# A change to a kernel

A Trainium2 kernel in Tile for eight cores. Each change is traced through the code before it is run; then its result is given, and at the end why.

## The inputs

From the reference program:

~~~python
kernel_name = 'mk_cond_seq_d2_seqx_r2_dd6e07'
~~~

The reference program's inputs, by name, type and shape, before any split over the cores:

~~~text
x: bfloat16 [8, 1024, 512]
cond_2048: bfloat16 [8, 1024]
mask_BxS_ff1: bfloat16 [8, 1024]
L0_cond_norm_w: bfloat16 [512]
L0_cond_norm_b: bfloat16 [512]
L0_cond_q_w: bfloat16 [512, 512]
L0_cond_q_b: bfloat16 [512]
L0_cond_k_w: bfloat16 [512, 512]
L0_cond_k_b: bfloat16 [512]
L0_cond_v_w: bfloat16 [512, 512]
L0_cond_v_b: bfloat16 [512]
L0_cond_emb_w: bfloat16 [1024, 1024]
L0_cond_emb_b: bfloat16 [1024]
L0_cond_sb_norm_w: bfloat16 [512]
L0_cond_sb_norm_b: bfloat16 [512]
L0_cond_out_w: bfloat16 [512, 512]
L0_cond_out_b: bfloat16 [512]
L1_cond_ln_g: bfloat16 [512]
L1_cond_ln_b: bfloat16 [512]
L1_cond_ada_w: bfloat16 [1536, 1024]
L1_cond_ada_b: bfloat16 [1536]
L1_cond_in_proj_w: bfloat16 [2048, 512]
L1_cond_conv_w: bfloat16 [1024, 4]
L1_cond_conv_b: bfloat16 [1024]
L1_cond_x_proj_w: bfloat16 [96, 1024]
L1_cond_dt_proj_w: bfloat16 [1024, 64]
L1_cond_dt_proj_b: bfloat16 [1024]
L1_cond_A_log: bfloat16 [1024, 16]
L1_cond_D_param: bfloat16 [1024]
L1_cond_out_proj_w: bfloat16 [512, 1024]
~~~

## The kernel

This version passes the check below. Parts that the changes do not touch are left out, as marked.

~~~python
import concourse.bass as bass
import concourse.tile as tile
from concourse import mybir
BF = mybir.dt.bfloat16
F32 = mybir.dt.float32
I32 = mybir.dt.int32
ALU = mybir.AluOpType
ACTF = mybir.ActivationFunctionType
AX = mybir.AxisListType
T = 1024
D = 512
H = 16
DI = 1024
N = 16
TB = 256
NB = T // TB
NS = TB // 128
NG = 4
SAFE = 3600.0
BIG = 1.0e36
DA_LEAD = 3
CB = 5
EV = 2
def input_shard_spec():
    ax = ("core_a", "core_b", "hbm")
    return {
        "x": (ax, None, None),
        "cond_2048": (ax, None),
        "mask_BxS_ff1": (ax, None),
    }
def kernel(tc, ins, outs):
    nc = tc.nc
    out_d = outs[0]
    V, S, G, PE, SY = nc.vector, nc.scalar, nc.gpsimd, nc.tensor, nc.sync
    from contextlib import ExitStack
    with ExitStack() as es:
        cp = es.enter_context(tc.sbuf_pool(name="const", bufs=1))
        at = es.enter_context(tc.sbuf_pool(name="attn", bufs=2))
        pS = es.enter_context(tc.tile_pool(name="pS", bufs=2, space=bass.MemoryType.PSUM))
        pB = es.enter_context(tc.tile_pool(name="pB", bufs=2, space=bass.MemoryType.PSUM))
        pY = es.enter_context(tc.tile_pool(name="pY", bufs=1, space=bass.MemoryType.PSUM))
        pG = es.enter_context(tc.tile_pool(name="pG", bufs=2, space=bass.MemoryType.PSUM))
        dr = es.enter_context(tc.tile_pool(name="dram", bufs=2, space=bass.MemoryType.DRAM))
        def gen(shape, dt, name):
            return pG.tile(shape, dt, name=name, tag="gen")
        rot = [0]
        def gen0(shape, dt, name):
            pool, tag = ((pG, "gen"), (pS, "S"), (pB, "b"))[rot[0] % 3]
            rot[0] += 1
            return pool.tile(shape, dt, name=name, tag=tag)
        def gen1(shape, dt, name):
            pool, tag = ((pG, "gen"), (pB, "b"))[rot[0] % 2]
            rot[0] += 1
            return pool.tile(shape, dt, name=name, tag=tag)
        def run(g):
            for _ in g:
                pass
        su_cm = tc.sbuf_pool(name="start", bufs=2)
        su = su_cm.__enter__()
        wk = su
        xs = su.tile([128, 8, D], BF, name="xs", bufs=1)
# ... lines 62 to 64 left out
        vrow = su.tile([128, 2, 128], BF, name="vrow", bufs=1)
# ... lines 66 to 82 left out
        wk_ = su.tile([128, 4, D], BF, name="wk_", bufs=1)
        SY.dma_start(out=wk_[:], in_=ins["L0_cond_k_w"].rearrange("(k p) e -> p k e", p=128))
        wq_ = su.tile([128, 4, D], BF, name="wq_", bufs=1)
        S.dma_start(out=wq_[:], in_=ins["L0_cond_q_w"].rearrange("(k p) e -> p k e", p=128))
        mrow = su.tile([128, T], BF, name="mrow", bufs=1)
        S.dma_start(out=mrow[:], in_=ins["mask_BxS_ff1"].rearrange("b t -> (b t)").partition_broadcast(128))
        wv = su.tile([128, 4, D], BF, name="wv", bufs=1)
        SY.dma_start(out=wv[:], in_=ins["L0_cond_v_w"].rearrange("(k p) e -> p k e", p=128))
        ident = cp.tile([128, 128], BF, name="ident")
        V.memset(ident[:], 1.0)
        G.affine_select(out=ident[:], in_=ident[:], pattern=[[1, 128]], base=0, channel_multiplier=-1,
                        compare_op=ALU.is_equal, fill=0.0)
        sel = cp.tile([128, TB], BF, name="sel")
        V.memset(sel[:], 0.0)
        V.memset(sel[0:1, :], 1.0)
        vbrow = su.tile([128, D], BF, name="vbrow", bufs=1)
        V.memset(vbrow[:], 0.0)
        SY.dma_start(out=vbrow[0:1, :], in_=ins["L0_cond_v_b"].rearrange("(o e) -> o e", o=1))
        NR1 = ld_rows(1, [("cond_2048", 8), ("L0_cond_sb_norm_w", 4), ("L0_cond_sb_norm_b", 4), ("L0_cond_emb_b", 8),
                          ("L1_cond_ln_g", 4), ("L1_cond_ln_b", 4), ("L1_cond_ada_b", 12), ("L1_cond_D_param", 8)])
        embw = su.tile([128, 8, DI], BF, name="embw", bufs=1)
# ... lines 104 to 106 left out
        wo = cp.tile([128, 4, D], BF, name="wo")
        SY.dma_start(out=wo[:], in_=ins["L0_cond_out_w"].rearrange("(k p) e -> p k e", p=128))
        obrow = cp.tile([128, D], BF, name="obrow")
        V.memset(obrow[:], 0.0)
        SY.dma_start(out=obrow[0:1, :], in_=ins["L0_cond_out_b"].rearrange("(o e) -> o e", o=1))
        cbrow = cp.tile([128, DI], BF, name="cbrow")
        G.memset(cbrow[:], 0.0)
        SY.dma_start(out=cbrow[0:1, :], in_=ins["L1_cond_conv_b"].rearrange("(o e) -> o e", o=1))
        cw = cp.tile([128, 8, 4], BF, name="cw")
        SY.dma_start(out=cw[:], in_=ins["L1_cond_conv_w"].rearrange("(e p) k -> p e k", p=128))
        al = cp.tile([128, 8, N], BF, name="al")
        SY.dma_start(out=al[:], in_=ins["L1_cond_A_log"].rearrange("(e p) n -> p e n", p=128))
        cbc = su.tile([128, DI], BF, name="cbc", bufs=1)
        SY.dma_start(out=cbc[:], in_=ins["cond_2048"].rearrange("b t -> (b t)").partition_broadcast(128))
        kT = cp.tile([98, 6, T], BF, name="kT")
        qT = cp.tile([96, 6, T], BF, name="qT")
        qz = cp.tile([98, H, TB], BF, name="qz")
# ... lines 124 to 129 left out
        def rstd_of(var_ap, n, name):
            v = at.tile([128, 8], F32, name=name + "_v", tag="rs_v")
            y = at.tile([128, 8], F32, name=name + "_y", tag="rs_y", bufs=4)
            t = at.tile([128, 8], F32, name=name + "_t", tag="rs_t")
            V.tensor_scalar(v[:, :n], var_ap, 1e-5, None, ALU.add)
            V.tensor_scalar(y[:, :n].bitcast(I32), v[:, :n].bitcast(I32), 1, None, ALU.arith_shift_right)
            V.tensor_scalar(y[:, :n].bitcast(I32), y[:, :n].bitcast(I32), -1.0, float(0x5F3759DF), ALU.mult, ALU.add)
            for _ in range(3):
                V.tensor_tensor(t[:, :n], y[:, :n], y[:, :n], ALU.mult)
                V.scalar_tensor_tensor(t[:, :n], t[:, :n], -0.5, v[:, :n], ALU.mult, ALU.mult)
                V.scalar_tensor_tensor(y[:, :n], t[:, :n], 1.5, y[:, :n], ALU.add, ALU.mult)
            return y
        st = su.tile([128, 8, 6], F32, name="st0", bufs=1)
        mv0 = su.tile([128, 8, 2], F32, name="mv0", bufs=1)
        xh = su.tile([128, 8, D], BF, name="xh", bufs=1)
        xT = su.tile([128, 4, T], BF, name="xT", bufs=1)
# ... lines 146 to 153 left out
        vc = cp.tile([128, 2, 52], F32, name="vc")
        def vec_group(grp, n):
            vps = gen0([128, 128], BF, "vps")
            PE.transpose(vps[:], vrow[:, grp, :], ident[:])
            V.tensor_copy(vc[:, grp, 0:n], vps[:, 0:n])
        def vec(k):
            g, a, n = rows[k]
            return vc[:, g, a:a + n]
# ... lines 162 to 174 left out
        czs = su.tile([16, T], BF, name="czs", bufs=1)
        V.memset(czs[:], 0.0)
        cz = dr.tile([16, T], BF, name="cz", tag="cz", bufs=1)
        SY.dma_start(out=cz[:], in_=czs[:])
        kb, qb = vec("L0_cond_k_b"), vec("L0_cond_q_b")
        blk3 = su.tile([96, 3], BF, name="blk3", bufs=1)
# ... lines 181 to 183 left out
        def qk_proj(t, half):
            m = 96 if t < 5 else 32
            for w, o, which in ((wk_, kT, 0), (wq_, qT, 1)):
                ps = gen0([96, 512], F32, "qkp")
                for k in range(4):
                    PE.matmul(ps[0:m, :], w[:, k, 96 * t:96 * t + m], xT[:, k, 512 * half:512 * half + 512],
                              start=(k == 0), stop=(k == 3))
                dst = o[0:m, t, 512 * half:512 * half + 512]
                if which == 0:
                    S.activation(dst, ps[0:m, :], ACTF.Identity, bias=kb[0:m, t:t + 1])
                else:
                    V.tensor_scalar(dst, ps[0:m, :], qb[0:m, t:t + 1], None, ALU.add)
        va = cp.tile([128, 8, H, 33], BF, name="va")
        def v_proj(s):
            ps = gen0([128, 512], F32, "vp")
            for k in range(4):
                PE.matmul(ps[:], xT[:, k, 128 * s:128 * s + 128], wv[:, k, :], start=(k == 0), stop=False)
            PE.matmul(ps[:], sel[:, 0:128], vbrow[:], start=False, stop=True)
            src = ps[:].rearrange("p (h c) -> p h c", c=32)
            if s % 2 == 0:
                V.tensor_scalar(va[:, s, :, 0:32], src, mv_[:, s:s + 1], None, ALU.mult)
            else:
                S.activation(va[:, s, :, 0:32], src, ACTF.Copy, scale=mv_[:, s:s + 1])
            G.tensor_copy(va[:, s, :, 32:33], mw[:, s:s + 1].unsqueeze(2).broadcast_to((128, H, 1)))
        sqp = pY.tile([128, 2, 6, 8, 3], F32, name="sqp", tag="yps")
        def norms(t):
            for w, o in ((0, qT), (1, kT)):
                sq = su.tile([96, T], BF, name="sq", tag="sq", bufs=3)
                if w == 0:
                    V.tensor_tensor(sq[:], o[0:96, t, :], o[0:96, t, :], ALU.mult)
                else:
                    S.activation(sq[:], o[0:96, t, :], ACTF.Square)
                for s in range(8):
                    PE.matmul(sqp[:, w, t, s, :], sq[:, 128 * s:128 * s + 128], blk3[:],
                              start=(t == 0 and w == 0 and s == 0), stop=True, skip_group_check=True)
# ... lines 219 to 223 left out
        mx = su.tile([128, 2], BF, name="mx", bufs=1)
        mxf = su.tile([128, 2], F32, name="mxf", bufs=1)
# ... lines 226 to 230 left out
        mxa = su.tile([1, 2], F32, name="mxa", bufs=1)
        V.reduce_max(mxa[:], mxp[:], AX.X)
        flag = su.tile([1, 1], F32, name="flag", bufs=1)
        V.tensor_tensor(flag[:], mxa[:, 0:1], mxa[:, 1:2], ALU.mult)
        flagi = su.tile([1, 1], I32, name="flagi", bufs=1)
        V.tensor_scalar(flag[:], flag[:], SAFE, None, ALU.is_le)
        V.tensor_scalar(flagi[:], flag[:], -1.0, 1.0, ALU.mult, ALU.add)
        mmax = cp.tile([128, 1], F32, name="mmax")
        V.reduce_max(mmax[:], mrow[:], AX.X)
        mw = cp.tile([128, 8], F32, name="mw")
        V.tensor_scalar(mw[:], vec("mask_BxS_ff1"), mmax[:], 1.0e6, ALU.subtract, ALU.mult)
        S.activation(mw[:], mw[:], ACTF.Exp)
        mv_ = cp.tile([128, 8], F32, name="mv_")
# ... lines 244 to 247 left out
        cb_ = cp.tile([128, 8], BF, name="cb_")
        cth = cp.tile([128, 8], F32, name="cth")
        chalf = cp.tile([128, 8], F32, name="chalf")
        ev = cp.tile([128, 8], F32, name="ev")
        s0 = {}
        def affine(name, wv_, bv_, sc, sh, half):
            a = cp.tile([128, 4], F32, name=name + "a")
            b = cp.tile([128, 4], F32, name=name + "b")
            t1 = cp.tile([128, 4], F32, name=name + "t")
            V.tensor_scalar(t1[:], sc, 1.0, None, ALU.add)
            V.tensor_tensor(a[:], wv_, t1[:], ALU.mult)
            V.tensor_tensor(b[:], bv_, t1[:], ALU.mult)
            V.tensor_tensor(b[:], b[:], sh, ALU.add)
            if half:
                V.tensor_scalar(a[:], a[:], 0.5, None, ALU.mult)
                V.tensor_scalar(b[:], b[:], 0.5, None, ALU.mult)
            return a, b
        cwf = cp.tile([128, 8, 4], F32, name="cwf")
        V.tensor_scalar(cwf[:], cw[:], 0.5, None, ALU.mult)
        cdg = cp.tile([128, 8, 4, 128], BF, name="cdg")
        ddg = cp.tile([128, 8, 128], BF, name="ddg")
        dpar = vec("L1_cond_D_param")
        for e in range(8):
            for k in range(4):
                G.tensor_scalar(cdg[:, e, k, :], ident[:], cwf[:, e, k:k + 1], 1.0, ALU.mult, ALU.mult)
            G.tensor_scalar(ddg[:, e, :], ident[:], dpar[:, e:e + 1], 1.0, ALU.mult, ALU.mult)
        nA = cp.tile([128, 8, N], F32, name="nA")
        S.activation(nA[:], al[:], ACTF.Exp)
        V.tensor_scalar(nA[:], nA[:], -1.0, None, ALU.mult)
        hl = cp.tile([128, 8, N], F32, name="hl")
        halo = cp.tile([128, 8, 3], BF, name="halo")
        G.memset(halo[:], 0.0)
        ybuf = {}
        nt_of = (6, 5, 5)
        def fill_q(t0):
            for a in range(3):
                V.tensor_copy(qz[32 * a:32 * a + 32, a:a + 3 * nt_of[a] - 2:3, :],
                              qT[32 * a:32 * a + 32, 0:nt_of[a], t0:t0 + TB])
        HG = 7
        def attn_prep(i):
            ybuf[i] = at.tile([128, NS, D], BF, name=f"y{i}", tag="y", bufs=2)
            fill_q(i * TB)
            SY.dma_start(out=qz[96:97, :, :], in_=cz[:, i * TB:i * TB + TB].rearrange("(o h) t -> o h t", o=1))
        cur = {}
        def attn_unit(i, h, mg):
            hh = h % HG
            nh = min(HG, H - (h - hh))
            sp = pS.tile([128, 2, TB], F32, name="sps", tag="S")
            for g in range(2):
                m = 2 * mg + g
                PE.matmul(sp[:, g, :], kT[:, h // 3, 128 * m:128 * m + 128], qz[:, h, :], start=True, stop=True)
            yield
            pe = at.tile([128, 2, TB], BF, name="pexp", tag="pexp", bufs=4)
            S.activation(pe[:], sp[:], ACTF.Exp)
            yield
            if hh == 0 and mg == 0:
                cur["ps"] = pY.tile([128, NS, HG, 33], F32, name="yps", tag="yps")
            yp = cur["ps"]
            for g in range(2):
                m = 2 * mg + g
                for s in range(NS):
                    PE.matmul(yp[:, s, hh, :], pe[:, g, 128 * s:128 * s + 128], va[:, m, h, :],
                              start=(hh == 0 and m == 0 and s == 0), stop=(m == 7), skip_group_check=True)
            if hh == nh - 1 and mg == 3:
                h0 = h - hh
                y = ybuf[i]
                rd = at.tile([128, NS, HG], F32, name="rden", tag="rden")
                V.reciprocal(rd[:, :, 0:nh], yp[:, :, 0:nh, 32])
                for s in range(NS):
                    V.tensor_tensor(y[:, s, 32 * h0:32 * (h0 + nh)].rearrange("p (h c) -> p h c", c=32),
                                    yp[:, s, 0:nh, 0:32], rd[:, s, 0:nh].unsqueeze(2).broadcast_to((128, nh, 32)),
                                    ALU.mult)
        def attn_list(i):
            return [(i, h, mg) for h in range(H) for mg in range(4)]
        fv = nc.values_load(flagi[0:1, 0:1], min_val=0, max_val=1)
        with tc.If(fv > 0):
            mb = su.tile([1, T], F32, name="mb", bufs=1)
            V.tensor_scalar(mb[:], mrow[0:1, :], mmax[0:1, :], 1.0e6, ALU.subtract, ALU.mult)
            mbb = su.tile([1, T], BF, name="mbb", bufs=1)
# ... lines 327 to 333 left out
            cm = su.tile([128, 8, 16], F32, name="cm", bufs=1)
            for i in range(NB):
                fill_q(i * TB)
                SY.dma_start(out=qz[96:97, :, :], in_=cz[:, i * TB:i * TB + TB].rearrange("(o h) t -> o h t", o=1))
                for s in range(NS):
                    for h in range(H):
                        m2 = su.tile([128, 2], F32, name="m2", tag="m2")
                        for half in range(2):
                            sp = gen([128, 512], F32, "smx")
                            PE.matmul(sp[:], qz[:, h, 128 * s:128 * s + 128], kT[:, h // 3, 512 * half:512 * half + 512],
                                      start=True, stop=True)
                            V.reduce_max(m2[:, half:half + 1], sp[:], AX.X)
                        V.tensor_tensor(cm[:, NS * i + s, h:h + 1], m2[:, 0:1], m2[:, 1:2], ALU.max)
            cmb = su.tile([128, 8, 16], BF, name="cmb", bufs=1)
            V.tensor_scalar(cmb[:], cm[:], -1.0, None, ALU.mult)
            for s in range(8):
                ct = gen([16, 128], BF, "ctp")
                PE.transpose(ct[:], cmb[:, s, :], ident[:])
                V.tensor_copy(czs[:, 128 * s:128 * s + 128], ct[:])
            SY.dma_start(out=cz[:], in_=czs[:])
        wip = cp.tile([128, 4, 2 * DI], BF, name="wip")
        wxp = cp.tile([128, 8, 96], BF, name="wxp")
        wdt = cp.tile([128, 8, 128], BF, name="wdt")
        wop = cp.tile([128, 8, D], BF, name="wop")
        adv = cp.tile([128, 12], F32, name="adv")
        ctb = su.tile([128, DI], BF, name="ctb", bufs=1)
        def p_cond():
            V.tensor_scalar(chalf[:], vec("cond_2048"), 0.5, None, ALU.mult)
            S.activation(cth[:], chalf[:], ACTF.Tanh)
            V.scalar_tensor_tensor(cb_[:], cth[:], 1.0, chalf[:], ALU.add, ALU.mult)
            S.activation(ctb[:], cbc[:], ACTF.Tanh, scale=0.5)
            V.scalar_tensor_tensor(ctb[:], ctb[:], 1.0, cbc[:], ALU.add, ALU.mult)
        def p_emb():
            eps_ = gen1([128, 8], F32, "embps")
            for e in range(8):
                for k in range(8):
                    PE.matmul(eps_[:, e:e + 1], embw[:, k, 128 * e:128 * e + 128], cb_[:, k:k + 1],
                              start=(k == 0), stop=(k == 7))
            V.tensor_tensor(ev[:], eps_[:], vec("L0_cond_emb_b"), ALU.add)
            s0["ab"] = affine("s0", vec("L0_cond_sb_norm_w"), vec("L0_cond_sb_norm_b"), ev[:, 0:4], ev[:, 4:8], True)
        aws = {}
        def p_ada_ld(c):
            aw = su.tile([128, 2, DI], BF, name="aw", tag="aw", bufs=3)
            SY.dma_start(out=aw[:], in_=ins["L1_cond_ada_w"][256 * c:256 * c + 256, :].rearrange("(j p) c -> p j c", p=128))
            aws[c] = aw
        def p_ada(c, j):
            if j == 0:
                p_ada_ld(c)
            junk = su.tile([128, DI], BF, name="junk", bufs=1, tag="junk")
            e = 2 * c + j
            V.scalar_tensor_tensor(junk[:], aws[c][:, j, :], 0.5, ctb[:], ALU.mult, ALU.mult, accum_out=adv[:, e:e + 1])
            if e == 11:
                V.tensor_tensor(adv[:], adv[:], vec("L1_cond_ada_b"), ALU.add)
                s0["ab1"] = affine("s1", vec("L1_cond_ln_g"), vec("L1_cond_ln_b"), adv[:, 4:8], adv[:, 0:4], False)
        ipns = {}
        def p_wip(e):
            if e % 4 == 0:
                ipn = su.tile([128, 4, D], BF, name="ipn", tag="ipn", bufs=3)
                SY.dma_start(out=ipn[:], in_=ins["L1_cond_in_proj_w"][128 * e:128 * e + 512, :].rearrange(
                    "(j p) d -> p j d", p=128))
                ipns["t"] = ipn
            pt = gen1([128, 4, 128], BF, "wtp")
            for k in range(4):
                PE.transpose(pt[:, k, :], ipns["t"][:, e % 4, 128 * k:128 * k + 128], ident[:])
            dst = wip[:, :, 128 * e:128 * e + 128]
            V.tensor_scalar(dst, pt[:], 1.0 if e < 8 else 0.5, None, ALU.mult)
        def p_small():
            nt = su.tile([96, DI], BF, name="xpn", bufs=1)
            SY.dma_start(out=nt[:], in_=ins["L1_cond_x_proj_w"][:, :])
            pt = gen1([128, 8, 96], BF, "wtp2")
            for e in range(8):
                PE.transpose(pt[:, e, :], nt[:, 128 * e:128 * e + 128], ident[0:96, 0:96])
            V.tensor_copy(wxp[:], pt[:])
            nt = su.tile([128, 8, 128], BF, name="dtn", bufs=1)
            G.memset(nt[:].rearrange("p e r -> p (e r)"), 0.0)
            SY.dma_start(out=nt[:, :, 0:64], in_=ins["L1_cond_dt_proj_w"].rearrange("(e p) r -> p e r", p=128))
            SY.dma_start(out=nt[:, :, 96:97], in_=ins["L1_cond_dt_proj_b"].rearrange("(e p o) -> p e o", p=128, o=1))
            pt = gen1([128, 8, 128], BF, "wtp3")
            for e in range(8):
                PE.transpose(pt[:, e, :], nt[:, e, :], ident[:])
            V.tensor_copy(wdt[:], pt[:])
            V.tensor_scalar(cbrow[:], cbrow[:], 0.5, None, ALU.mult)
        def p_wop(j):
            opn = su.tile([128, DI], BF, name="opn", tag="opn")
            SY.dma_start(out=opn[:], in_=ins["L1_cond_out_proj_w"][128 * j:128 * j + 128, :])
            V.tensor_scalar(opn[:], opn[:], adv[:, 8 + j:9 + j], None, ALU.mult)
            pt = gen1([128, 8, 128], BF, "wtp4")
            for e in range(8):
                PE.transpose(pt[:, e, :], opn[:, 128 * e:128 * e + 128], ident[:])
            V.tensor_copy(wop[:, :, 128 * j:128 * j + 128], pt[:])
        prep = [p_cond, p_emb]
        prep += [lambda c=c, j=j: p_ada(c, j) for c in range(6) for j in range(2)]
        prep += [lambda e=e: p_wip(e) for e in range(16)]
        prep += [p_small]
        prep += [lambda j=j: p_wop(j) for j in range(4)]
        attn_prep(0)
        units = attn_list(0)
        done = 0
        for k, a in enumerate(units):
            for _ in attn_unit(*a):
                pass
            want = len(prep) * (k + 1) // len(units)
            while done < want:
                prep[done]()
                done += 1
        s0a, s0b = s0["ab"]
        s1a, s1b = s0["ab1"]
        B = {}
        su_cm.__exit__(None, None, None)
        wk = es.enter_context(tc.sbuf_pool(name="late", bufs=2, reuse_waits="tile"))
        def layer_norm(src, name):
            stt = wk.tile([128, NS, 6], F32, name="st", tag="st")
            mv = wk.tile([128, NS, 2], F32, name="mv", tag="mv")
            for s in range(NS):
                V.bn_stats(stt[:, s, :], src[:, s, :])
                V.bn_aggr(mv[:, s, :], stt[:, s, :])
            rs = rstd_of(mv[:, :, 1], NS, name)
            yn = wk.tile([128, NS, D], BF, name="yn", tag="yn", bufs=1)
            for s in range(NS):
                V.tensor_scalar(yn[:, s, :], src[:, s, :], mv[:, s, 0:1], rs[:, s:s + 1], ALU.subtract, ALU.mult)
            return yn
        def together(gens):
            live = list(gens)
            while live:
                for g in list(live):
                    try:
                        next(g)
                    except StopIteration:
                        live.remove(g)
                if live:
                    yield
        def staggered(gens, gap):
            todo, live, n = list(gens), [], 0
            while todo or live:
                for g in list(live):
                    try:
                        next(g)
                    except StopIteration:
                        live.remove(g)
                if todo and n % gap == 0:
                    g = todo.pop(0)
                    try:
                        next(g)
                        live.append(g)
                    except StopIteration:
                        pass
                n += 1
                if todo or live:
                    yield
        def tr4(src, k, name):
            pt = gen([128, NS, 128], BF, name)
            for s in range(NS):
                PE.transpose(pt[:, s, :], src[:, s, 128 * k:128 * k + 128], ident[:])
            return pt[:].rearrange("p s t -> p (s t)")
        def front(i):
            b = B[i] = dict(u={}, z={})
            x1 = b["x1"] = wk.tile([128, NS, D], BF, name="x1", tag="x1", bufs=3)
            SY.dma_start(out=x1[:], in_=x_r[:, NS * i:NS * i + NS, :])
            yn = layer_norm(ybuf[i], "lnb")
            hT = wk.tile([128, 4, TB], BF, name="hT", tag="hT")
            yield
            def l0t(k):
                ptf = tr4(yn, k, "ynp")
                yield
                xh_ = wk.tile([128, TB], BF, name="xh_", tag="xh_")
                th = wk.tile([128, TB], BF, name="th", tag="th")
                S.activation(th[:], ptf, ACTF.Tanh, bias=s0b[:, k:k + 1], scale=s0a[:, k:k + 1])
                V.tensor_scalar(xh_[:], ptf, s0a[:, k:k + 1], s0b[:, k:k + 1], ALU.mult, ALU.add)
                yield
                V.scalar_tensor_tensor(hT[:, k, :], th[:], 1.0, xh_[:], ALU.add, ALU.mult)
            yield from staggered([l0t(k) for k in range(4)], 1)
            yield
            def l0b(s):
                ps = gen([128, D], F32, "ops")
                for k in range(4):
                    PE.matmul(ps[:], hT[:, k, 128 * s:128 * s + 128], wo[:, k, :], start=(k == 0), stop=False)
                PE.matmul(ps[:], sel[:, 0:128], obrow[:], start=False, stop=True)
                yield
                V.tensor_tensor(x1[:, s, :], ps[:], x1[:, s, :], ALU.add)
            yield from staggered([l0b(s) for s in range(NS)], 1)
            xn = layer_norm(x1, "lnc")
            xnT = wk.tile([128, 4, TB], BF, name="xnT", tag="hT")
            yield
            def l1t(k):
                ptf = tr4(xn, k, "xnp")
                yield
                S.activation(xnT[:, k, :], ptf, ACTF.Identity, bias=s1b[:, k:k + 1], scale=s1a[:, k:k + 1])
            yield from staggered([l1t(k) for k in range(4)], 1)
            yield
            def inproj(ps, e0):
                for g in range(2):
                    e = e0 + g
                    for k in range(4):
                        PE.matmul(ps[:, g, :], wip[:, k, 128 * e:128 * e + 128], xnT[:, k, :],
                                  start=(k == 0), stop=(k == 3))
            def inx(e0):
                xin = wk.tile([128, 2, TB + 3], BF, name="xin", tag="xin")
                ps = gen([128, 2, TB], F32, "ips")
                inproj(ps, e0)
                G.tensor_copy(xin[:, :, 0:3], halo[:, e0:e0 + 2, :])
                yield
                S.copy(xin[:, :, 3:TB + 3], ps[:])
                yield
                if i + 1 < NB:
                    G.tensor_copy(halo[:, e0:e0 + 2, :], xin[:, :, TB:TB + 3])
                pc = gen([128, 2, TB], F32, "cps")
                for g in range(2):
                    e = e0 + g
                    for k in range(4):
                        PE.matmul(pc[:, g, :], cdg[:, e, k, :], xin[:, g, k:k + TB], start=(k == 0), stop=False)
                    PE.matmul(pc[:, g, :], cbrow[:, 128 * e:128 * e + 128], sel[:], start=False, stop=True)
                yield
                th = wk.tile([128, 2, TB], BF, name="thu", tag="thu")
                S.activation(th[:], pc[:], ACTF.Tanh)
                yield
                ut = wk.tile([128, 2, TB], BF, name="u", tag="u", bufs=6)
                V.scalar_tensor_tensor(ut[:], th[:], 1.0, pc[:], ALU.add, ALU.mult)
                for g in range(2):
                    b["u"][e0 + g] = ut[:, g, :]
            yield from staggered([inx(e) for e in range(0, 8, 2)], 3)
            yield
            ps = gen([96, TB], F32, "xdp")
            for e in range(8):
                PE.matmul(ps[:], wxp[:, e, :], b["u"][e], start=(e == 0), stop=(e == 7))
            xd = wk.tile([128, TB], BF, name="xd", tag="xd")
# ... lines 559 to 561 left out
            cd = dr.tile([16, TB], BF, name="cd", tag="cd", bufs=4)
            SY.dma_start(out=cd[:], in_=xd[80:96, :])
            yield
            b["C"] = []
            for g in range(N // NG):
                Cb = wk.tile([128, NG, TB], BF, name="Cb", tag="Cb", bufs=CB)
                SY.dma_start(out=Cb[:].rearrange("p n t -> p (n t)"),
                             in_=cd[NG * g:NG * g + NG, :].rearrange("n t -> (n t)").partition_broadcast(128))
                b["C"].append(Cb)
            def bdiag():
                bp = gen([128, NS, 128], BF, "btp")
                for s in range(NS):
                    PE.transpose(bp[:, s, :], xd[:, 128 * s:128 * s + 128], ident[:])
                yield
                Bt = wk.tile([128, NS, 16], BF, name="Bt", tag="Bt")
                V.tensor_copy(Bt[:], bp[:, :, 64:80])
                yield
                b["dB"] = {}
                for g in range(N // NG):
                    for s in range(NS):
                        dB = wk.tile([128, NG, 128], BF, name="dB", tag="dB", bufs=8 * NS)
                        G.affine_select(out=dB[:], in_=Bt[:, s, NG * g:NG * g + NG].unsqueeze(2).broadcast_to((128, NG, 128)),
                                        pattern=[[0, NG], [1, 128]], base=0, channel_multiplier=-1,
                                        compare_op=ALU.is_equal, fill=0.0)
                        b["dB"][g, s] = dB
                        yield
            def dtchain():
                zr = wk.tile([128, 8, TB], BF, name="zr", tag="zr", bufs=1)
                def dtp(e0):
                    ps = gen([128, 2, TB], F32, "dtp")
                    for g in range(2):
                        PE.matmul(ps[:, g, :], wdt[:, e0 + g, :], xd[:], start=True, stop=True)
                    yield
                    S.copy(zr[:, e0:e0 + 2, :], ps[:])
                yield from staggered([dtp(e) for e in range(0, 8, 2)], 1)
                yield
                dt_ = b["dt"] = wk.tile([128, 8, TB], BF, name="dt_", tag="dt_")
                zf = zr[:].rearrange("p e t -> p (e t)")
                df = dt_[:].rearrange("p e t -> p (e t)")
                V.tensor_scalar(df, zf, 40.0, None, ALU.min)
                yield
                S.activation(df, df, ACTF.Exp)
                yield
                S.activation(df, df, ACTF.Ln, bias=1.0)
                yield
                yield
                V.tensor_tensor(df, df, zf, ALU.max)
                yield
                du = wk.tile([128, 8, TB], BF, name="du", tag="zr", bufs=1)
                if i > 0:
                    a0 = b["a0"] = wk.tile([128, 8, N], F32, name="a0", tag="a0")
                    G.tensor_tensor(a0[:], nA[:], dt_[:, :, 0:1].broadcast_to((128, 8, N)), ALU.mult)
                for e in range(8):
                    G.tensor_tensor(du[:, e, :], dt_[:, e, :], b["u"][e], ALU.mult)
                    if e % 2 == 1:
                        yield
                    if e == 1 and i > 0:
                        S.activation(a0[:], a0[:], ACTF.Exp)
                G.memset(dt_[:, :, 0:1], BIG)
                yield
                b["dT"] = wk.tile([128, NS, DI], BF, name="dT", tag="dT")
                def dtt(s):
                    pt = gen([128, 8, 128], BF, "dup")
                    for e in range(8):
                        PE.transpose(pt[:, e, :], du[:, e, 128 * s:128 * s + 128], ident[:])
                    yield
                    V.tensor_copy(b["dT"][:, s, :], pt[:].rearrange("p e t -> p (e t)"))
                yield from staggered([dtt(s) for s in range(NS)], 1)
            def inz(e0):
                ps = gen([128, 2, TB], F32, "zps")
                inproj(ps, 8 + e0)
                yield
                th = wk.tile([128, 2, TB], BF, name="thz", tag="thu")
                S.activation(th[:], ps[:], ACTF.Tanh)
                yield
                zt = wk.tile([128, 2, TB], BF, name="z", tag="z", bufs=6)
                V.scalar_tensor_tensor(zt[:], th[:], 1.0, ps[:], ALU.add, ALU.mult)
                for g in range(2):
                    b["z"][e0 + g] = zt[:, g, :]
            def zchain():
                for _ in range(4):
                    yield
                yield from staggered([inz(e) for e in range(0, 8, 2)], 3)
            yield from together([dtchain(), bdiag(), zchain()])
        NP = 64
        def where(p):
            i, r = divmod(p, NP)
            j, r = divmod(r, 8)
            return i, j, r // 2, 2 * (r % 2)
        st_ = {}
        def sc_c(i, j):
            if i > 0:
                c = st_["c", i, j] = wk.tile([128, N], BF, name="c", tag="c", bufs=3)
                G.tensor_tensor(c[:], B[i]["a0"][:, j, :], hl[:, j, :], ALU.mult)
        def sc_dA(p):
            i, j, g, n0 = where(p)
            dA = st_["dA", p] = wk.tile([128, 2, TB], F32, name="dA", tag="dA", bufs=DA_LEAD + 1)
            for n in range(2):
                nn = NG * g + n0 + n
                S.activation(dA[:, n, :], B[i]["dt"][:, j, :], ACTF.Exp, scale=nA[:, j, nn:nn + 1])
        def sc_b(p):
            i, j, g, n0 = where(p)
            bp = st_["b", p] = pB.tile([128, 2, TB], F32, name="bps", tag="b")
            for s in range(NS):
                for n in range(2):
                    PE.matmul(bp[:, n, 128 * s:128 * s + 128], B[i]["dT"][:, s, 128 * j:128 * j + 128],
                              B[i]["dB"][g, s][:, n0 + n, :], start=(s == 0 and n == 0), stop=(i == 0),
                              skip_group_check=True)
            if i > 0:
                nn = NG * g + n0
                PE.matmul(bp[:, :, 0], ident[:], st_["c", i, j][:, nn:nn + 2], start=False, stop=True,
                          skip_group_check=True)
        def sc_scan(p):
            i, j, g, n0 = where(p)
            if n0 == 0:
                st_["h", i, j, g] = wk.tile([128, NG, TB], BF, name="h", tag="h", bufs=5)
# ... lines 678 to 686 left out
        def sc_y(p):
            i, j, g, n0 = where(p)
            if n0 != 2:
                return
            if g == 0:
                st_["y"] = pY.tile([128, TB], F32, name="ysum", tag="ysum")
                PE.matmul(st_["y"][:], ddg[:, j, :], B[i]["u"][j], start=True, stop=False)
            h = st_.pop(("h", i, j, g))
            for n in range(NG):
                PE.matmul(st_["y"][:], ident[:], h[:, n, :], start=False, stop=(NG * g + n == N - 1))
        def sc_yz(p):
# ... lines 698 to 700 left out
            if j == 0:
                B[i]["yz"] = wk.tile([128, 8, TB], BF, name="yz", tag="yz", bufs=1)
# ... lines 703 to 709 left out
        def outp(i):
            b = B[i]
            mines = []
            for s in range(NS):
                mine = wk.tile([128, D], BF, name="mine", tag="mine")
                if i == NB - 1:
                    ps = st_["fps", s]
                else:
                    ps = gen([128, D], F32, "fps")
                    for e in range(8):
                        PE.matmul(ps[:], b["yz"][:, e, 128 * s:128 * s + 128], wop[:, e, :], start=(e == 0), stop=(e == 7))
                yield
                V.tensor_tensor(mine[:], ps[:], b["x1"][:, s, :], ALU.add)
                mines.append(mine)
            yield
            for s in range(NS):
                for c in range(2):
                    every = wk.tile([128, 8, 256], BF, name="every", tag="every", bufs=EV)
                    mc = mines[s][:, 256 * c:256 * c + 256]
                    with tc.collective(replica_groups=[list(range(8))], shared_outs=[every[:]], sems=1) as cc:
                        (recv,) = cc.sems
                        cc.remote_dma_broadcast_einops(every[:], mc, remote_sem=recv, repeat="R p f -> S p R f")
                        cc.wait_inc(recv, 16, acquire=[every[:]])
                    t0 = TB * i + 128 * s
                    o = out_d[:, t0:t0 + 128, 256 * c:256 * c + 256].rearrange("r p d -> p r d")
                    SY.dma_start(out=o, in_=every[:])
                    for _ in range(8 if i + 1 < NB else 0):
                        yield
        def chain(*gens):
            for g in gens:
                yield from g
                yield
        def attn_run(i, start, rate):
            attn_prep(i)
            yield
            todo, live, acc = attn_list(i), [], 0.0
            while todo or live:
                for g in list(live):
                    try:
                        next(g)
                    except StopIteration:
                        live.remove(g)
                acc += rate
                while todo and acc >= 1.0:
                    acc -= 1.0
                    g = attn_unit(*todo.pop(0))
                    next(g)
                    live.append(g)
                yield
        def idle(n):
            for _ in range(n):
                yield
        ET = mybir.EngineType
        with tc.manual_schedule(engines={ET.PE, ET.Activation, ET.DVE, ET.Pool, ET.SP}):
            run(together([front(0), attn_run(1, 0, 1.3)]))
            bgs = []
            def advance():
                for g in list(bgs):
                    try:
                        next(g)
                    except StopIteration:
                        bgs.remove(g)
            total = NB * NP
            for p in range(DA_LEAD):
                sc_dA(p)
            sc_b(0)
            for p in range(total + 6):
                i, r = divmod(p, NP)
                if r == 0 and p < total:
                    if i > 0:
                        bgs.append(chain(idle(6), outp(i - 1)))
                    if i + 1 < NB:
                        bgs.append(front(i + 1))
                    if i + 2 < NB:
                        bgs.append(attn_run(i + 2, 0, 1.1))
                if (p + 4) % 8 == 0 and p + 4 < total:
                    sc_c((p + 4) // NP, (p + 4) % NP // 8)
                if p + DA_LEAD < total:
                    sc_dA(p + DA_LEAD)
                if p + 1 < total:
                    sc_b(p + 1)
                if p < total:
                    sc_scan(p)
                if p - 3 >= 0 and p - 3 < total:
                    sc_y(p - 3)
                if p - 4 >= 0 and p - 4 < total:
                    sc_yz(p - 4)
                advance()
            while bgs:
                advance()
            run(outp(NB - 1))
~~~

## The check

Each version is built for the chip and then run in the instruction-level simulator with its race detector on. The run must end, and the outputs must be finite and agree with the reference within bounds. A version can fail by a data race, a semaphore race, a deadlock, NaN or inf, wrong values, a read of memory that it has not written, or a refusal by the build. The simulator fills memory that was never written with NaN and refuses most reads of bytes that still belong to an earlier tile. Tile gives a tile its slot at its first write; tiles of one tag take their slots in the order in which the code first writes them, while other ready work may be reordered; a deadlock over slots is found when the kernel is built.

## Change 1, to the kernel above

~~~diff
--- before.py
+++ after.py
@@ -19,6 +19,7 @@
 SAFE = 3600.0
 BIG = 1.0e36
 DA_LEAD = 3
+R0, R1, R2 = 1.2, 2.0, 1.0
 CB = 5
 EV = 2
 def input_shard_spec():
@@ -277,6 +278,21 @@
         hl = cp.tile([128, 8, N], F32, name="hl")
         halo = cp.tile([128, 8, 3], BF, name="halo")
         G.memset(halo[:], 0.0)
+        wip = cp.tile([128, 4, 2 * DI], BF, name="wip")
+        ipns = {}
+        def p_wip(e):
+            if e % 4 == 0:
+                ipn = su.tile([128, 4, D], BF, name="ipn", tag="ipn", bufs=3)
+                SY.dma_start(out=ipn[:], in_=ins["L1_cond_in_proj_w"][128 * e:128 * e + 512, :].rearrange(
+                    "(j p) d -> p j d", p=128))
+                ipns["t"] = ipn
+            pt = gen0([128, 4, 128], BF, "wtp")
+            for k in range(4):
+                PE.transpose(pt[:, k, :], ipns["t"][:, e % 4, 128 * k:128 * k + 128], ident[:])
+            dst = wip[:, :, 128 * e:128 * e + 128]
+            V.tensor_scalar(dst, pt[:], 1.0 if e < 8 else 0.5, None, ALU.mult)
+        for e in range(16):
+            p_wip(e)
         ybuf = {}
         nt_of = (6, 5, 5)
         def fill_q(t0):
@@ -292,7 +308,8 @@
         def attn_unit(i, h, mg):
             hh = h % HG
             nh = min(HG, H - (h - hh))
-            sp = pS.tile([128, 2, TB], F32, name="sps", tag="S")
+            pool, tag = (pB, "b") if i == 0 and mg % 2 == 1 else (pS, "S")
+            sp = pool.tile([128, 2, TB], F32, name="sps", tag=tag)
             for g in range(2):
                 m = 2 * mg + g
                 PE.matmul(sp[:, g, :], kT[:, h // 3, 128 * m:128 * m + 128], qz[:, h, :], start=True, stop=True)
@@ -351,7 +368,6 @@
                 PE.transpose(ct[:], cmb[:, s, :], ident[:])
                 V.tensor_copy(czs[:, 128 * s:128 * s + 128], ct[:])
             SY.dma_start(out=cz[:], in_=czs[:])
-        wip = cp.tile([128, 4, 2 * DI], BF, name="wip")
         wxp = cp.tile([128, 8, 96], BF, name="wxp")
         wdt = cp.tile([128, 8, 128], BF, name="wdt")
         wop = cp.tile([128, 8, D], BF, name="wop")
@@ -364,7 +380,7 @@
             S.activation(ctb[:], cbc[:], ACTF.Tanh, scale=0.5)
             V.scalar_tensor_tensor(ctb[:], ctb[:], 1.0, cbc[:], ALU.add, ALU.mult)
         def p_emb():
-            eps_ = gen1([128, 8], F32, "embps")
+            eps_ = gen([128, 8], F32, "embps")
             for e in range(8):
                 for k in range(8):
                     PE.matmul(eps_[:, e:e + 1], embw[:, k, 128 * e:128 * e + 128], cb_[:, k:k + 1],
@@ -385,22 +401,10 @@
             if e == 11:
                 V.tensor_tensor(adv[:], adv[:], vec("L1_cond_ada_b"), ALU.add)
                 s0["ab1"] = affine("s1", vec("L1_cond_ln_g"), vec("L1_cond_ln_b"), adv[:, 4:8], adv[:, 0:4], False)
-        ipns = {}
-        def p_wip(e):
-            if e % 4 == 0:
-                ipn = su.tile([128, 4, D], BF, name="ipn", tag="ipn", bufs=3)
-                SY.dma_start(out=ipn[:], in_=ins["L1_cond_in_proj_w"][128 * e:128 * e + 512, :].rearrange(
-                    "(j p) d -> p j d", p=128))
-                ipns["t"] = ipn
-            pt = gen1([128, 4, 128], BF, "wtp")
-            for k in range(4):
-                PE.transpose(pt[:, k, :], ipns["t"][:, e % 4, 128 * k:128 * k + 128], ident[:])
-            dst = wip[:, :, 128 * e:128 * e + 128]
-            V.tensor_scalar(dst, pt[:], 1.0 if e < 8 else 0.5, None, ALU.mult)
         def p_small():
             nt = su.tile([96, DI], BF, name="xpn", bufs=1)
             SY.dma_start(out=nt[:], in_=ins["L1_cond_x_proj_w"][:, :])
-            pt = gen1([128, 8, 96], BF, "wtp2")
+            pt = gen([128, 8, 96], BF, "wtp2")
             for e in range(8):
                 PE.transpose(pt[:, e, :], nt[:, 128 * e:128 * e + 128], ident[0:96, 0:96])
             V.tensor_copy(wxp[:], pt[:])
@@ -408,7 +412,7 @@
             G.memset(nt[:].rearrange("p e r -> p (e r)"), 0.0)
             SY.dma_start(out=nt[:, :, 0:64], in_=ins["L1_cond_dt_proj_w"].rearrange("(e p) r -> p e r", p=128))
             SY.dma_start(out=nt[:, :, 96:97], in_=ins["L1_cond_dt_proj_b"].rearrange("(e p o) -> p e o", p=128, o=1))
-            pt = gen1([128, 8, 128], BF, "wtp3")
+            pt = gen([128, 8, 128], BF, "wtp3")
             for e in range(8):
                 PE.transpose(pt[:, e, :], nt[:, e, :], ident[:])
             V.tensor_copy(wdt[:], pt[:])
@@ -417,25 +421,43 @@
             opn = su.tile([128, DI], BF, name="opn", tag="opn")
             SY.dma_start(out=opn[:], in_=ins["L1_cond_out_proj_w"][128 * j:128 * j + 128, :])
             V.tensor_scalar(opn[:], opn[:], adv[:, 8 + j:9 + j], None, ALU.mult)
-            pt = gen1([128, 8, 128], BF, "wtp4")
+            pt = gen([128, 8, 128], BF, "wtp4")
             for e in range(8):
                 PE.transpose(pt[:, e, :], opn[:, 128 * e:128 * e + 128], ident[:])
             V.tensor_copy(wop[:, :, 128 * j:128 * j + 128], pt[:])
         prep = [p_cond, p_emb]
         prep += [lambda c=c, j=j: p_ada(c, j) for c in range(6) for j in range(2)]
-        prep += [lambda e=e: p_wip(e) for e in range(16)]
         prep += [p_small]
         prep += [lambda j=j: p_wop(j) for j in range(4)]
-        attn_prep(0)
-        units = attn_list(0)
-        done = 0
-        for k, a in enumerate(units):
-            for _ in attn_unit(*a):
-                pass
-            want = len(prep) * (k + 1) // len(units)
-            while done < want:
-                prep[done]()
-                done += 1
+        def attn_run(i, rate):
+            attn_prep(i)
+            yield
+            todo, live, acc = attn_list(i), [], 0.0
+            while todo or live:
+                for g in list(live):
+                    try:
+                        next(g)
+                    except StopIteration:
+                        live.remove(g)
+                acc += rate() if callable(rate) else rate
+                while todo and acc >= 1.0:
+                    acc -= 1.0
+                    g = attn_unit(*todo.pop(0))
+                    next(g)
+                    live.append(g)
+                yield
+        done = k = 0
+        ET = mybir.EngineType
+        with tc.manual_schedule(engines={ET.PE, ET.Activation}):
+            for _ in attn_run(0, 1):
+                k += 1
+                want = min(len(prep), len(prep) * k // 64)
+                while done < want:
+                    prep[done]()
+                    done += 1
+        while done < len(prep):
+            prep[done]()
+            done += 1
         s0a, s0b = s0["ab"]
         s1a, s1b = s0["ab1"]
         B = {}
@@ -480,11 +502,15 @@
                 n += 1
                 if todo or live:
                     yield
+        early = [True]
+        def genf(shape, dt, name):
+            return gen1(shape, dt, name) if early[0] else gen(shape, dt, name)
         def tr4(src, k, name):
-            pt = gen([128, NS, 128], BF, name)
+            pt = genf([128, NS, 128], BF, name)
             for s in range(NS):
                 PE.transpose(pt[:, s, :], src[:, s, 128 * k:128 * k + 128], ident[:])
             return pt[:].rearrange("p s t -> p (s t)")
+        later = []
         def front(i):
             b = B[i] = dict(u={}, z={})
             x1 = b["x1"] = wk.tile([128, NS, D], BF, name="x1", tag="x1", bufs=3)
@@ -504,7 +530,7 @@
             yield from staggered([l0t(k) for k in range(4)], 1)
             yield
             def l0b(s):
-                ps = gen([128, D], F32, "ops")
+                ps = genf([128, D], F32, "ops")
                 for k in range(4):
                     PE.matmul(ps[:], hT[:, k, 128 * s:128 * s + 128], wo[:, k, :], start=(k == 0), stop=False)
                 PE.matmul(ps[:], sel[:, 0:128], obrow[:], start=False, stop=True)
@@ -528,7 +554,7 @@
                                   start=(k == 0), stop=(k == 3))
             def inx(e0):
                 xin = wk.tile([128, 2, TB + 3], BF, name="xin", tag="xin")
-                ps = gen([128, 2, TB], F32, "ips")
+                ps = genf([128, 2, TB], F32, "ips")
                 inproj(ps, e0)
                 G.tensor_copy(xin[:, :, 0:3], halo[:, e0:e0 + 2, :])
                 yield
@@ -536,7 +562,7 @@
                 yield
                 if i + 1 < NB:
                     G.tensor_copy(halo[:, e0:e0 + 2, :], xin[:, :, TB:TB + 3])
-                pc = gen([128, 2, TB], F32, "cps")
+                pc = genf([128, 2, TB], F32, "cps")
                 for g in range(2):
                     e = e0 + g
                     for k in range(4):
@@ -550,9 +576,9 @@
                 V.scalar_tensor_tensor(ut[:], th[:], 1.0, pc[:], ALU.add, ALU.mult)
                 for g in range(2):
                     b["u"][e0 + g] = ut[:, g, :]
-            yield from staggered([inx(e) for e in range(0, 8, 2)], 3)
-            yield
-            ps = gen([96, TB], F32, "xdp")
+            yield from staggered([inx(e) for e in range(0, 8, 2)], 3 if i else 2)
+            yield
+            ps = genf([96, TB], F32, "xdp")
             for e in range(8):
                 PE.matmul(ps[:], wxp[:, e, :], b["u"][e], start=(e == 0), stop=(e == 7))
             xd = wk.tile([128, TB], BF, name="xd", tag="xd")
@@ -569,7 +595,7 @@
                              in_=cd[NG * g:NG * g + NG, :].rearrange("n t -> (n t)").partition_broadcast(128))
                 b["C"].append(Cb)
             def bdiag():
-                bp = gen([128, NS, 128], BF, "btp")
+                bp = genf([128, NS, 128], BF, "btp")
                 for s in range(NS):
                     PE.transpose(bp[:, s, :], xd[:, 128 * s:128 * s + 128], ident[:])
                 yield
@@ -588,7 +614,7 @@
             def dtchain():
                 zr = wk.tile([128, 8, TB], BF, name="zr", tag="zr", bufs=1)
                 def dtp(e0):
-                    ps = gen([128, 2, TB], F32, "dtp")
+                    ps = genf([128, 2, TB], F32, "dtp")
                     for g in range(2):
                         PE.matmul(ps[:, g, :], wdt[:, e0 + g, :], xd[:], start=True, stop=True)
                     yield
@@ -612,8 +638,8 @@
                     a0 = b["a0"] = wk.tile([128, 8, N], F32, name="a0", tag="a0")
                     G.tensor_tensor(a0[:], nA[:], dt_[:, :, 0:1].broadcast_to((128, 8, N)), ALU.mult)
                 for e in range(8):
-                    G.tensor_tensor(du[:, e, :], dt_[:, e, :], b["u"][e], ALU.mult)
-                    if e % 2 == 1:
+                    (G if i else V).tensor_tensor(du[:, e, :], dt_[:, e, :], b["u"][e], ALU.mult)
+                    if e % 2 == 1 and i:
                         yield
                     if e == 1 and i > 0:
                         S.activation(a0[:], a0[:], ACTF.Exp)
@@ -621,14 +647,14 @@
                 yield
                 b["dT"] = wk.tile([128, NS, DI], BF, name="dT", tag="dT")
                 def dtt(s):
-                    pt = gen([128, 8, 128], BF, "dup")
+                    pt = genf([128, 8, 128], BF, "dup")
                     for e in range(8):
                         PE.transpose(pt[:, e, :], du[:, e, 128 * s:128 * s + 128], ident[:])
                     yield
                     V.tensor_copy(b["dT"][:, s, :], pt[:].rearrange("p e t -> p (e t)"))
                 yield from staggered([dtt(s) for s in range(NS)], 1)
             def inz(e0):
-                ps = gen([128, 2, TB], F32, "zps")
+                ps = genf([128, 2, TB], F32, "zps")
                 inproj(ps, 8 + e0)
                 yield
                 th = wk.tile([128, 2, TB], BF, name="thz", tag="thu")
@@ -642,7 +668,11 @@
                 for _ in range(4):
                     yield
                 yield from staggered([inz(e) for e in range(0, 8, 2)], 3)
-            yield from together([dtchain(), bdiag(), zchain()])
+            if i:
+                yield from together([dtchain(), bdiag(), zchain()])
+            else:
+                later.append(staggered([inz(e) for e in range(0, 8, 2)], 3))
+                yield from together([dtchain(), bdiag()])
         NP = 64
         def where(p):
             i, r = divmod(p, NP)
@@ -739,49 +769,45 @@
             for g in gens:
                 yield from g
                 yield
-        def attn_run(i, start, rate):
-            attn_prep(i)
-            yield
-            todo, live, acc = attn_list(i), [], 0.0
-            while todo or live:
-                for g in list(live):
-                    try:
-                        next(g)
-                    except StopIteration:
-                        live.remove(g)
-                acc += rate
-                while todo and acc >= 1.0:
-                    acc -= 1.0
-                    g = attn_unit(*todo.pop(0))
-                    next(g)
-                    live.append(g)
-                yield
         def idle(n):
             for _ in range(n):
                 yield
-        ET = mybir.EngineType
+        rate_now = [R0]
+        def attn_all():
+            for i in range(1, NB):
+                yield from attn_run(i, lambda: rate_now[0])
+                ready.append(i)
+        ready = []
         with tc.manual_schedule(engines={ET.PE, ET.Activation, ET.DVE, ET.Pool, ET.SP}):
-            run(together([front(0), attn_run(1, 0, 1.3)]))
-            bgs = []
+            bgs = [attn_all()]
+            tick = [0]
+            def noted(g):
+                yield from g
+                print('FRONT END', tick[0])
             def advance():
                 for g in list(bgs):
                     try:
                         next(g)
                     except StopIteration:
                         bgs.remove(g)
+                tick[0] += 1
+                while ready:
+                    print('FRONT', ready[0], tick[0])
+                    bgs.insert(0, noted(front(ready.pop(0))))
+            for _ in front(0):
+                advance()
+            early[0] = False
+            print('SCAN0', tick[0])
+            bgs += later
             total = NB * NP
             for p in range(DA_LEAD):
                 sc_dA(p)
             sc_b(0)
             for p in range(total + 6):
                 i, r = divmod(p, NP)
-                if r == 0 and p < total:
-                    if i > 0:
-                        bgs.append(chain(idle(6), outp(i - 1)))
-                    if i + 1 < NB:
-                        bgs.append(front(i + 1))
-                    if i + 2 < NB:
-                        bgs.append(attn_run(i + 2, 0, 1.1))
+                rate_now[0] = R1 if p < 14 else R2
+                if r == 0 and 0 < p < total:
+                    bgs.append(chain(idle(6), outp(i - 1)))
                 if (p + 4) % 8 == 0 and p + 4 < total:
                     sc_c((p + 4) // NP, (p + 4) % NP // 8)
                 if p + DA_LEAD < total:
~~~

### Trace

1. Diff hunks in order:
   - `R0, R1, R2 = 1.2, 2.0, 1.0`: pacing constants.
   - `wip` and `p_wip` move ahead of the `If`. The `wtp` PSUM tile now comes from `gen0` (tags gen, S, b).
   - `attn_unit`: for i=0 and odd `mg`, `sps` uses pB tag b.
   - `p_emb`, `p_small`, `p_wop`: `gen1` becomes `gen`.
   - Attention 0 is pipelined by `attn_run(0, 1)` with PE and Activation manual. `prep` loses 16 entries.
   - `genf` gives front(0) pG and pB while `early`. The `inx` gap becomes 2 for i=0. For i=0 `du` runs on V without yields, and the z chain goes to `later`.
   - The main loop: one `attn_all` stream runs all later attentions, and each front starts when its attention ends, no longer at r == 0. Prints are added.

2. `p_wip` early. It reads `ident` and its own DMA tile `ipn`, both written before the transposes. Each `wtp` is one 1 KiB tile, read by V at once. pS, pB and pG hold two banks each and pY one for each of its two tags, eight in all. `wip` stays in `cp`, so the pool total is unchanged. Every writer of `wip` comes before `inproj`.

3. Attention 0. A unit takes three `next` calls: scores, exp, PV. Units start in iterations 1..64, and the last PV is in iteration 66. Each trip traces the older PV, then the exp of the last unit, then the new scores, so every `sps` slot has its reader ahead of its reuse. `prep` has 2+12+1+4 = 19 entries; at k=64 `want` is 19. `s0["ab"]` and `s0["ab1"]` exist before use.

4. Rate 2.0: does pS with two slots block? `acc` is below 1 before the add, so at most two units start per trip, after the two previous exps were traced. `pexp` needs two slots at a time plus two being written, of 4. This suspicion is closed by `for g in list(live)` preceding the start loop.

5. `genf` in front(0). With gap 2, `pc` of one chain is read by V at n+4, before the next chain's `pc` at that n. Slots in gen and b are free in trace order. `early[0] = False` comes before `sc_b(0)`.
   `du` on V writes bf16 SBUF from bf16 SBUF inputs, which is legal. Tile orders the G memset of `dt_[:, :, 0:1]` behind those reads.
   `later`: four `inz` chains start at p=0,3,6,9 and end at p=11. `xnT` of front 0 stays in the hT tag until then; front 1 comes afterwards.

6. Length of front(0) in yields: LN 1; l0t 5 (6); 1 (7); l0b 2 (9); 1 (10); l1t 4 (14); 1 (15); inx with gap 2, 10 (25); 1 (26); after `cd` 1 (27); `dtchain` 4+1+1+1+1+1+1+1+2 = 13 (40). Lines 559 to 561 are left out and may hold y more yields.
   For i>0, inx has 13 yields and `dtchain` 17 (four more in the `du` loop), giving 47 + y.

7. Attention 1 with y=0. The first tick is `attn_prep(1)`, then 39 trips at 1.2 give 46 units. The remaining 18 go at rate 2 in p=0..8. PV of the last is at p=10, the generator ends at p=11, and front(1) first runs at p=12. It ends at p=59. Its deadlines are `sc_c` at 60, `sc_dA(64)` at 61 and `sc_b(64)` at 63: met.

8. Attention 2: p=12,13 start four units, p=14..73 start sixty. It ends at p=76, and front(2) runs p=77..124. `sc_b(128)` is at p=127: met.

9. Attention 3: 64 units at rate 1 in p=77..140. The exp of the last is at 141, PV at 142, the end at 143. Front(3) runs from p=144, and its last segment is segment 47, at p=191.
   `together` starts at segment 30, p=174. Chain segments: `dt_` and min at 179, `a0` at 184, its Exp at 185, BIG memset at 188, `dT` tile with the first `dtt` transposes at 189, copy of s=0 at 190, copy of s=1 at 191.

10. Reader: at p=191, `if p + 1 < total: sc_b(p + 1)` calls `sc_b(192)`, where i=3, j=0. It reads `B[i]["dT"][:, s, 0:128]` for s=0 and s=1. `advance()` stands at the end of the same trip, so `V.tensor_copy(b["dT"][:, s, :], ...)` for s=1 is traced after the matmul. Tile's dependency goes from earlier write to later read in trace order, so this read has no writer. Half the tile is unwritten by its owner, and with tag dT at two slots those bytes held front(1)'s dT.

11. Does y rescue it? With y=1 there are 40 trips at 1.2. In floating point the fifth sum is 1.9999999999999998, so one unit starts there and the count stays one short at multiples of five: 47 units, 17 left, p=0..8 again. Front(3) still starts at 144 and its last segment is at 192. At p=191 neither half is written, and `sc_dA(192)` at 189 also precedes the BIG memset in that trip. With y=2: 49 units, 15 left in p=0..7, front(3) starts at 142 and ends at 142+49 = 191, the same miss. In the kernel before, front(3) started at p=128 and had 16 more trips.

12. Other places. u has 6 slots: front(1)'s third u is written near p=37, and its old reader is traced at p=13. Cb has 5 slots: SP waits after p=42, 107 and 174, but `attn_prep` DMAs are at p=11 and 76 and the x1 loads at p=12, 77 and 144, so none sits behind a blocked Cb. x1 with three slots: outp(0) reads the first by about p=73, before front(3). `ybuf[3]` takes the slot of `ybuf[1]`, read at p=12. No slot cycle appears. `sc_scan` and `sc_yz` are partly left out and are not judged.

13. Weighing: the early pieces hold, and fronts 1 and 2 meet their deadlines. Front(3) comes too late by at least one trip, on every schedule, since Tile's dependencies follow the trace. The expected first failure is the read by `sc_b(192)` of dT bytes not yet written by that tile. The older `dt_` and wrong values rank behind it. The prints are instrumentation around a full kernel.

Verdict before the run: it reads memory that it has not written, or goes out of bounds (chance of passing: 6 in 100).

### Result

The version read memory that it had not written, or went out of bounds.

~~~text
concourse.bass_interp.WorkerFailure: Worker process crashed during simulation: 1 (exit code 1), 2 (exit code 1), 3 (exit code 1), 4 (exit code 1), 5 (exit code 1), 6 (exit code 1), 7 (exit code 1), 8 (exit code 1)
Worker 1 raised RuntimeError: Attempt to read data for sbuf tensor dT_8776 (id: 1080) accessed memory that's potentially conflicting with
- dT_5309 (line 648, id: 640)
(The other workers' errors are in this exception's `raised`, and on stderr.)
~~~

## Trying a fix

Step 10 found this fault: `dT_8776` is likely block 3's tile as read by `sc_b(192)`, and `dT_5309`, from line 648, block 1's former owner of the slot. A repair must start `front(3)` earlier; the `R2` pace of attentions 2 and 3 alone does so.

~~~diff
--- before.py
+++ after.py
@@ -20,5 +20,5 @@
 BIG = 1.0e36
 DA_LEAD = 3
-R0, R1, R2 = 1.2, 2.0, 1.0
+R0, R1, R2 = 1.2, 2.0, 1.1
 CB = 5
 EV = 2
~~~

With no hidden yields, `front(2)` starts near p=72 and `front(3)` near p=134. Its last `dT` copy comes near p=180, before `sc_b(192)` at p=191, with about ten trips spare for lines 559 to 561. Its third `u` comes near p=159, after the old reader at p=140. New overlap with `outp` uses at most two gen slots. No tile grows. A later fault in `sc_scan` or `sc_yz` could still show. Chance of passing: 84 in 100.

The patched version passed the check.

The run confirms that `R2` = 1.1 brings `front(3)` in ahead of `sc_b(192)`; the patched version was not run on a chip. By count, with no hidden yields, the last `dT` copy comes at p=181, nine trips clear of p=190. An earlier start of `front(3)` is one repair, not the only one as the try's "must" has it: the scan loop could also be held until the front has ended. The patch cures the fault and keeps every part of the change, giving up only the slower spread of attentions 2 and 3. No line ties `front(i)` to the scan, so the cure rests on this count of trips, and the count on lines 559 to 561, which are left out.

## Why change 1 failed

The rule, from the code and the message: Tile's dependencies go from an earlier write to a later read in trace order, so a read traced ahead of its tile's write has no writer. Nothing in the scan loop waits for a front.

Before the change `bgs.append(front(i + 1))` at `r == 0` protected these lines. It started `front(3)` at p=128 whatever pace the attentions had, and its last `dT` copy came at p=175, plus any yield in the left-out lines.

A chip would be harmed: the matmul is issued before the copy it needs and multiplies old bytes (not run).

The trace in hindsight. Steps 9 and 10 decided it, and their trip numbers recount exactly for y=0.

One side number is false. Step 12 says of the first `u` slot "its old reader is traced at p=13". `u[1]` is read by `sc_y(9)`, which the loop calls as `sc_y(p - 3)`, so at p=12. The slot is free long before p=37 all the same.

Steps 6 and 11 carried the left-out yields as y. The miss holds for y=0, 1 and 2, but the message does not tell half a tile unwritten from a whole one.

The message names `dT` but no block; the count and the patch that passed together point to the late `front(3)`. The `dt_` fault in step 11 needs y=1 and was not seen. The patched version lacks it for y=0 and 1, as its BIG memset then comes at p=178 or 179, ahead of `sc_dA(192)` at p=189.

To carry over. When a producer's start moves from a fixed loop index to the end of a rate-paced generator, count trips for every block, the last included, and compare the write of the bytes with their first read in the same trip order.
